# A change to a kernel

A Trainium2 kernel in Tile. Each change is traced through the code before it is run; then its result is given, and at the end why.

## The reference

~~~python
import numpy as np
import jax
import jax.numpy as jnp
def _softmax(x, axis=-1):
    return jax.nn.softmax(x, axis=axis)
def _gelu(x):
    return jax.nn.gelu(x, approximate=True)
def _silu(x):
    return jax.nn.silu(x)
def _sigmoid(x):
    return jax.nn.sigmoid(x)
def _layernorm(x, axis=-1, eps=1e-05):
    m = jnp.mean(x, axis=axis, keepdims=True)
    v = jnp.var(x, axis=axis, keepdims=True)
    return (x - m) / jnp.sqrt(v + eps)
def _scatter_add(tgt, idx, src, axis=0):
    return tgt.at[idx].add(src)
def _segment_sum(src, seg, n):
    return jax.ops.segment_sum(src, seg, n)
kernel_name = 'mk_xattn_ffn_d1_seqx_r4_0defcc'
def setup_inputs(seed: int=0):
    np.random.seed(seed)
    _w = jnp.asarray
    def _rec_inputs():
        import jax
        import jax.numpy as jnp
        _rk = jax.random.key(seed)
        x = 7.22e-05 + 1 * jax.random.normal(jax.random.fold_in(_rk, 1), (64, 128, 256), jnp.float32)
        _lenS = 128 - jax.random.randint(jax.random.fold_in(_rk, 7), (64,), 0, max(1, 128 // 4) + 1, jnp.int32)
        _lenS2 = 128 - jax.random.randint(jax.random.fold_in(_rk, 8), (64,), 0, max(1, 128 // 4) + 1, jnp.int32)
        _ctx_768P = jax.random.normal(jax.random.fold_in(_rk, 11), (64, 16, 192), jnp.float32)
        _ctx_768c = jax.random.dirichlet(jax.random.fold_in(_rk, 511), 0.3 * jnp.ones((16,), jnp.float32), (64, 128))
        _ctx_768t = jnp.einsum('bsk,bkd->bsd', _ctx_768c, _ctx_768P)
        _ctx_768t = _ctx_768t * jax.lax.rsqrt(jnp.mean(jnp.square(_ctx_768t)) + 1e-12) * 0.953939
        ctx_768 = -0.000191848 + 0.999787 * (_ctx_768t + 0.3 * jax.random.normal(jax.random.fold_in(_rk, 611), (64, 128, 192), jnp.float32))
        return (x, ctx_768)
    x, ctx_768 = _rec_inputs()
    def _L0_xattn_setup():
        import jax, jax.numpy as jnp
        import numpy as np
        HEADS = 16
        DIM_HEAD = 64
        QUERY_DIM = 256
        CONTEXT_DIM = 192
        INNER = HEADS * DIM_HEAD
        SCALE = DIM_HEAD ** (-0.5)
        key = jax.random.key(seed)
        ks = jax.random.split(key, 7)
        B, Sq, Skv = (4, 512, 512)
        x = jax.random.normal(ks[0], (B, Sq, QUERY_DIM), dtype=jnp.float32)
        context = jax.random.normal(ks[1], (B, Skv, CONTEXT_DIM), dtype=jnp.float32)
        w_q = jax.random.normal(ks[2], (QUERY_DIM, INNER), dtype=jnp.float32) / np.sqrt(QUERY_DIM)
        w_k = jax.random.normal(ks[3], (CONTEXT_DIM, INNER), dtype=jnp.float32) / np.sqrt(CONTEXT_DIM)
        w_v = jax.random.normal(ks[4], (CONTEXT_DIM, INNER), dtype=jnp.float32) / np.sqrt(CONTEXT_DIM)
        w_o = jax.random.normal(ks[5], (INNER, QUERY_DIM), dtype=jnp.float32) / np.sqrt(INNER)
        b_o = jax.random.normal(ks[6], (QUERY_DIM,), dtype=jnp.float32) * 0.02
        return {'x': x, 'context': context, 'w_q': w_q, 'w_k': w_k, 'w_v': w_v, 'w_o': w_o, 'b_o': b_o}
    _L0_xattn_all = _L0_xattn_setup()
    _L0_xattn_in = {k: v for k, v in _L0_xattn_all.items() if k in ('w_q', 'w_k', 'w_v', 'w_o', 'b_o')}
    del _L0_xattn_all
    def _L0_ffn_setup():
        import jax, jax.numpy as jnp
        import numpy as np
        B, T, D, H, E = (4, 512, 256, 512, 8)
        TOP_K = int(E * 0.25)
        key = jax.random.key(seed)
        ks = jax.random.split(key, 6)
        x = jax.random.normal(ks[0], (B, T, D), dtype=jnp.float32)
        gate = jax.random.normal(ks[1], (D, E), dtype=jnp.float32)
        W1 = jax.random.normal(ks[2], (E, D, H), dtype=jnp.float32) * D ** (-0.5)
        b1 = jnp.zeros((E, H), dtype=jnp.float32)
        W2 = jax.random.normal(ks[3], (E, H, D), dtype=jnp.float32) * H ** (-0.5)
        b2 = jnp.zeros((E, D), dtype=jnp.float32)
        return {'x': x, 'gate': gate, 'W1': W1, 'b1': b1, 'W2': W2, 'b2': b2}
    _L0_ffn_all = _L0_ffn_setup()
    _L0_ffn_in = {k: v for k, v in _L0_ffn_all.items() if k in ('gate', 'W1', 'b1', 'W2', 'b2')}
    del _L0_ffn_all
    return {'x': x, 'ctx_768': ctx_768, 'L0_xattn_w_q': _L0_xattn_in['w_q'], 'L0_xattn_w_k': _L0_xattn_in['w_k'], 'L0_xattn_w_v': _L0_xattn_in['w_v'], 'L0_xattn_w_o': _L0_xattn_in['w_o'], 'L0_xattn_b_o': _L0_xattn_in['b_o'], 'L0_ffn_gate': _L0_ffn_in['gate'], 'L0_ffn_W1': _L0_ffn_in['W1'], 'L0_ffn_b1': _L0_ffn_in['b1'], 'L0_ffn_W2': _L0_ffn_in['W2'], 'L0_ffn_b2': _L0_ffn_in['b2']}
def reference(x, ctx_768, L0_xattn_w_q, L0_xattn_w_k, L0_xattn_w_v, L0_xattn_w_o, L0_xattn_b_o, L0_ffn_gate, L0_ffn_W1, L0_ffn_b1, L0_ffn_W2, L0_ffn_b2):
    import jax
    import jax.numpy as jnp
    def _L0_xattn_ref(x, context, w_q, w_k, w_v, w_o, b_o):
        import jax, jax.numpy as jnp
        import numpy as np
        HEADS = 16
        DIM_HEAD = 64
        QUERY_DIM = 256
        CONTEXT_DIM = 192
        INNER = HEADS * DIM_HEAD
        SCALE = DIM_HEAD ** (-0.5)
        B, Sq, _ = x.shape
        Skv = context.shape[1]
        q = (x @ w_q).reshape(B, Sq, HEADS, DIM_HEAD).transpose(0, 2, 1, 3)
        k = (context @ w_k).reshape(B, Skv, HEADS, DIM_HEAD).transpose(0, 2, 1, 3)
        v = (context @ w_v).reshape(B, Skv, HEADS, DIM_HEAD).transpose(0, 2, 1, 3)
        sim = jnp.einsum('bhid,bhjd->bhij', q, k) * SCALE
        attn = jax.nn.softmax(sim, axis=-1)
        out = jnp.einsum('bhij,bhjd->bhid', attn, v)
        out = out.transpose(0, 2, 1, 3).reshape(B, Sq, INNER)
        return out @ w_o + b_o
    def _L0_ffn_ref(x, gate, W1, b1, W2, b2):
        import jax, jax.numpy as jnp
        import numpy as np
        B, T, D, H, E = (4, 512, 256, 512, 8)
        TOP_K = int(E * 0.25)
        raw_gate = jax.nn.softmax(jnp.einsum('btd,de->bte', x, gate), axis=-1)
        topk_scores, topk_idx = jax.lax.top_k(raw_gate, TOP_K)
        mask = jax.nn.one_hot(topk_idx, E, dtype=raw_gate.dtype).sum(axis=-2)
        gate_topk = mask * raw_gate
        gate_topk = gate_topk / jnp.maximum(gate_topk.sum(axis=-1, keepdims=True), 1e-12)
        h = jax.nn.relu(jnp.einsum('btd,edh->beth', x, W1) + b1[None, :, None, :])
        expert_out = jnp.einsum('beth,ehd->betd', h, W2) + b2[None, :, None, :]
        out = jnp.einsum('bte,betd->btd', gate_topk, expert_out)
        return out
    x = x + _L0_xattn_ref(_layernorm(x, axis=-1), ctx_768, L0_xattn_w_q, L0_xattn_w_k, L0_xattn_w_v, L0_xattn_w_o, L0_xattn_b_o)
    x = x + _L0_ffn_ref(_layernorm(x, axis=-1), L0_ffn_gate, L0_ffn_W1, L0_ffn_b1, L0_ffn_W2, L0_ffn_b2)
    return x
_drawn_inputs = setup_inputs
def setup_inputs(seed=0):
    import zlib
    import numpy as np
    out = dict(_drawn_inputs(seed))
    spreads = {'L0_ffn_b1': (0.0, 0.1), 'L0_ffn_b2': (0.0, 0.1)}
    factors = {}
    for name, (base, spread) in spreads.items():
        noise = np.random.default_rng([zlib.crc32(name.encode()), seed]).standard_normal(out[name].shape)
        drawn = base * np.exp(spread * noise) if base else spread * noise
        out[name] = jnp.asarray(drawn.astype(out[name].dtype))
    for name, factor in factors.items():
        out[name] = (out[name] * factor).astype(out[name].dtype)
    return out
~~~

## The kernel

This version passes the check below.

~~~python
from contextlib import ExitStack
import concourse.bass as bass
import concourse.tile as tile
from concourse import mybir
from concourse.bass import ts
from concourse.masks import make_identity
from concourse._compat import with_exitstack
F32 = mybir.dt.float32
FR = mybir.dt.float32r
BF = mybir.dt.bfloat16
I32 = mybir.dt.int32
AF = mybir.ActivationFunctionType
ALU = mybir.AluOpType
AX = mybir.AxisListType
PSUM = bass.MemoryType.PSUM
TB = 384
class Side:
    PAUSE = "pause"
    def __init__(self, pieces):
        self.pieces, self.stage, self.waits, self.done = pieces, None, False, False
    def step(self):
        got = next(self.pieces, None)
        self.waits = got == self.PAUSE
        if got is None:
            self.done = True
        elif isinstance(got, str) and not self.waits:
            self.stage = got
        return got
    def spare(self):
        if self.done or self.stage is not None or self.waits:
            return 0
        got = self.step()
        return got if isinstance(got, float) else 0
    def finish(self):
        while not self.done and self.stage is None:
            self.step()
    def run(self, stage):
        self.finish()
        assert self.stage == stage, (self.stage, stage)
        self.stage = None
        self.step()
@with_exitstack
def xattn_moe_kernel(
    ctx: ExitStack,
    tc: tile.TileContext,
    x: bass.AP,
    context: bass.AP,
    w_q: bass.AP,
    w_k: bass.AP,
    w_v: bass.AP,
    w_o: bass.AP,
    b_o: bass.AP,
    gate: bass.AP,
    W1: bass.AP,
    b1: bass.AP,
    W2: bass.AP,
    b2: bass.AP,
    out: bass.AP,
):
    nc = tc.nc
    P = 128
    B, S, D = x.shape
    C = context.shape[2]
    INNER = w_q.shape[1]
    DH = 64
    E, _, H = W1.shape
    G = 4
    NG = B // G
    T = G * S
    ND = D // P
    CB = C - P
    NI = INNER // P
    NH = H // P
    SCALE = DH ** -0.5
    EPS = 1e-5
    NTOK = B * S
    AHEAD = T + TB
    REG = NTOK - T + AHEAD
    NB = (2 * NTOK + E * (TB - 1)) // TB
    NBU = 2 * NTOK // TB + E // 2
    NBA = 7
    NT = TB // P
    assert NB % 2 == NBU % 2 and AHEAD % P == 0
    RW = D + E + 1
    TOK = D + E
    keep = ctx.enter_context(tc.tile_pool(name="keep", bufs=1))
    slots = nc.dram_tensor("slots", (E * REG + TB, RW), F32, kind="Internal").ap()
    ident = keep.tile([P, P], F32, name="ident")
    make_identity(nc, ident)
    b1T = keep.tile([P, NH, E], F32, name="b1T")
    free = keep.tile([P, E], F32, name="free")
    for e in range(E):
        nc.gpsimd.memset(free[:, e : e + 1], float(e * REG))
    empty = keep.tile([P, NT, RW], F32, name="empty")
    nc.gpsimd.memset(empty, 0.0)
    def empties():
        emptyi = keep.tile([P, NT], I32, name="emptyi")
        nc.gpsimd.iota(emptyi, pattern=[[P, NT]], base=NTOK, channel_multiplier=1)
        nc.vector.tensor_copy(empty[:, :, TOK], emptyi)
        nc.sync.dma_start(out=slots[E * REG :].rearrange("(i p) d -> p i d", p=P), in_=empty)
        nc.sync.dma_start(out=out[NTOK:].rearrange("(i p) d -> p i d", p=P), in_=empty[:, :, 0:D])
    small = ctx.enter_context(tc.tile_pool(name="small", bufs=2))
    rows = ctx.enter_context(tc.tile_pool(name="rows", bufs=1))
    order = keep.tile([P, G, E], F32, name="order")
    for e in range(E):
        nc.gpsimd.memset(order[:, :, e : e + 1], float(E - e))
    ones = keep.tile([P, P], BF, name="ones")
    nc.vector.memset(ones, 1.0)
    tri = keep.tile([P, P], BF, name="tri")
    nc.gpsimd.affine_select(
        out=tri, in_=ones, pattern=[[1, P]], compare_op=ALU.is_gt, fill=0.0, base=0, channel_multiplier=-1
    )
    toki = rows.tile([P, NG * G], I32, tag="nT", name="toki")
    nc.gpsimd.iota(toki, pattern=[[P, NG * G]], base=0, channel_multiplier=1)
    tok = keep.tile([P, NG * G], F32, name="tok")
    nc.vector.tensor_copy(tok, toki)
    half = keep.tile([P, G], F32, name="half")
    nc.gpsimd.memset(half, -0.5)
    QP = P // 4
    wg = keep.tile([P, ND, QP], F32, name="wg")
    nc.gpsimd.memset(wg, 0.0)
    def layernorm(xs, dst, name):
        mv = small.tile([P, G, 2], F32, tag="mv", name=f"mv_{name}")
        st = small.tile([P, G, 6], F32, tag="st", name=f"st_{name}")
        for t in range(G):
            nc.vector.bn_stats(st[:, t], xs[:, t, :])
            yield 0.35
        for t in range(G):
            nc.vector.bn_aggr(mv[:, t, :], st[:, t])
        yield 0.4
        rs = small.tile([P, G], F32, tag="rs", name=f"rs_{name}")
        nc.vector.tensor_scalar(rs, mv[:, :, 1], EPS, None, ALU.add)
        nc.gpsimd.tensor_tensor(rs, rs, half, ALU.pow)
        yield Side.PAUSE
        for t in range(G):
            nc.vector.tensor_scalar(
                dst[:, t, 0:D], xs[:, t, :], mv[:, t, 0:1], rs[:, t : t + 1], ALU.subtract, ALU.mult
            )
            yield 0.35
    def flat(p):
        return p.rearrange("p t s -> p (t s)")
    scaled = []
    def best(g, n, score, hot):
        m = small.tile([P, G], F32, tag="m", name=f"m{n}_{g}")
        nc.vector.tensor_reduce(m, score, AX.X, ALU.max)
        yield 0.23
        key = small.tile([P, G, E], F32, tag="key", name=f"key{n}_{g}")
        nc.vector.tensor_tensor(key, score, m.unsqueeze(2).to_broadcast([P, G, E]), ALU.is_equal)
        yield 0.23
        nc.vector.tensor_tensor(key, key, order, ALU.mult)
        yield 0.23
        km = small.tile([P, G], F32, tag="km", name=f"km{n}_{g}")
        nc.vector.tensor_reduce(km, key, AX.X, ALU.max)
        yield 0.23
        nc.vector.tensor_tensor(hot, key, km.unsqueeze(2).to_broadcast([P, G, E]), ALU.is_equal)
        yield 0.23
    def dispatch(g, xs):
        yield "out"
        nc.scalar.dma_start(
            out=out[g * T : (g + 1) * T].rearrange("(t p) d -> p t d", p=P), in_=xs
        )
        row = rows.tile([P, G, RW], F32, tag="row", name=f"row_{g}")
        yield from layernorm(xs, row, f"f{g}")
        nc.vector.tensor_copy(row[:, :, TOK], tok[:, ts(g, G)])
        yield "normalised"
        nT = rows.tile([P, ND, T], F32, tag="nT", name=f"nT_{g}")
        for c in range(ND):
            pt = ps_tr.tile([P, G, P], F32, tag="tr", name=f"np_{g}_{c}")
            for t in range(G):
                nc.tensor.transpose(pt[:, t, :], row[:, t, ts(c, P)], ident)
            (nc.scalar.copy if c == 0 else nc.vector.tensor_copy)(nT[:, c], flat(pt))
        yield "logits"
        pl = ps_mm.tile([P, T // 2], F32, tag="mm", name=f"pl_{g}")
        for h in range(2):
            for c in range(ND):
                nc.tensor.matmul(
                    pl[ts(2 * h + c, QP)], wg[:, c], nT[:, c, ts(h, T // 2)], start=True, stop=True
                )
        lg = nT[:, 0, 0 : T // 2]
        nc.scalar.copy(lg, pl)
        yield "turned"
        pg = ps_mm.tile([P, 2, P], F32, tag="mm", name=f"pg_{g}")
        for k in range(2):
            nc.tensor.transpose(pg[:, k], lg[:, ts(k, P)], ident)
        yield Side.PAUSE
        raw = small.tile([P, G, E], F32, tag="praw", name=f"praw_{g}")
        pgv = pg.rearrange("p k (h c e) -> p h k e c", h=2, c=ND)
        for h in range(2):
            nc.vector.tensor_reduce(raw[:, ts(h, 2)], pgv[:, h, :, 0:E], AX.X, ALU.add)
        yield 0.23
        m = small.tile([P, G], F32, tag="gm", name=f"gm_{g}")
        nc.vector.tensor_reduce(m, raw, AX.X, ALU.max)
        yield 0.23
        nc.vector.tensor_tensor(raw, raw, m.unsqueeze(2).to_broadcast([P, G, E]), ALU.subtract)
        yield "exp"
        nc.scalar.activation(raw, raw, AF.Exp)
        yield Side.PAUSE
        s = small.tile([P, G], F32, tag="gs", name=f"gs_{g}")
        nc.vector.tensor_reduce(s, raw, AX.X, ALU.add)
        yield 0.23
        nc.vector.reciprocal(s, s)
        yield 0.23
        nc.vector.tensor_tensor(raw, raw, s.unsqueeze(2).to_broadcast([P, G, E]), ALU.mult)
        yield 0.23
        hot1 = small.tile([P, G, E], F32, tag="hot1", name=f"hot1_{g}")
        yield from best(g, 1, raw, hot1)
        rest = small.tile([P, G, E], F32, tag="rest", name=f"rest_{g}")
        nc.vector.scalar_tensor_tensor(rest, hot1, -2.0, raw, ALU.mult, ALU.add)
        yield 0.23
        hot2 = small.tile([P, G, E], F32, tag="hot2", name=f"hot2_{g}")
        yield from best(g, 2, rest, hot2)
        both = small.tile([P, G + 1, E], BF, tag="both", name=f"both_{g}")
        nc.gpsimd.memset(both[:, G], 0.0)
        nc.vector.tensor_tensor(both[:, 0:G], hot1, hot2, ALU.add)
        yield "places"
        pr = ps_mm.tile([P, G + 1, E], F32, tag="mm", name=f"pr_{g}")
        nc.tensor.matmul(pr, tri, both, start=True, stop=False)
        for t in range(1, G + 1):
            last = t == G
            nc.tensor.matmul(pr[:, t:, :], ones, both[:, : G + 1 - t, :], start=False, stop=last)
        yield Side.PAUSE
        slot = small.tile([P, G, E], F32, tag="slot", name=f"slot_{g}")
        nc.vector.tensor_tensor(
            slot, pr[:, 0:G, :], free.unsqueeze(1).to_broadcast([P, G, E]), ALU.add
        )
        nc.vector.tensor_tensor(free, pr[:, G, :], free, ALU.add)
        yield 0.3
        sel = small.tile([P, 2, G], F32, tag="sel", name=f"sel_{g}")
        nc.vector.tensor_tensor(raw, raw, both[:, 0:G], ALU.mult)
        nc.vector.tensor_tensor(hot1, hot1, slot, ALU.mult)
        yield 0.23
        nc.vector.tensor_reduce(s, raw, AX.X, ALU.add)
        nc.vector.tensor_reduce(sel[:, 0], hot1, AX.X, ALU.add)
        yield 0.23
        nc.vector.tensor_scalar(s, s, 1e-12, None, ALU.max)
        nc.vector.tensor_tensor(hot2, hot2, slot, ALU.mult)
        yield 0.23
        nc.vector.reciprocal(s, s)
        nc.vector.tensor_reduce(sel[:, 1], hot2, AX.X, ALU.add)
        yield 0.23
        nc.vector.tensor_tensor(
            row[:, :, D : D + E], raw, s.unsqueeze(2).to_broadcast([P, G, E]), ALU.mult
        )
        idx = small.tile([P, 2, G], I32, tag="idx", name=f"idx_{g}")
        nc.vector.tensor_copy(idx, sel)
        for k in range(2 * G):
            if k % 3 == 0 or g == NG - 1:
                yield "scatter"
            t, n = divmod(k, 2)
            with tc.issue_after(scaled[-1]):
                d = nc.gpsimd.indirect_dma_start(
                    out=slots,
                    out_offset=bass.IndirectOffsetOnAxis(ap=idx[:, n, t : t + 1], axis=0),
                    in_=row[:, t, :],
                    in_offset=None,
                )
            tc.add_to_no_dep_group("dispatch", d.ins)
            tc.declare_no_dep(d.ins, group="dispatch", reason="each token and choice has its own slot")
            if g >= NG - 2:
                tc.add_to_no_dep_group("last", d.ins)
            if g == NG - 2:
                tc.declare_no_dep(d.ins, group="fill", reason="the empty slots are behind this group's")
    ps_mm = ctx.enter_context(tc.tile_pool(name="ps_mm", bufs=4, space=PSUM))
    ps_tr = ctx.enter_context(tc.tile_pool(name="ps_tr", bufs=2, space=PSUM))
    NK = -(-NTOK // TB)
    def numbered(meta, pattern, base, name):
        i = meta.tile([P] + [n for _, n in pattern], I32, tag="numbers", name=f"{name}i")
        nc.gpsimd.iota(i, pattern=pattern, base=base, channel_multiplier=0)
        f = meta.tile([P] + [n for _, n in pattern], F32, name=name)
        nc.vector.tensor_copy(f, i)
        return f
    def schedule(meta, n, count, begin, name):
        blk = numbered(meta, [[1, n], [0, E + 1]], 0, f"blk{name}")
        cum = meta.tile([P, E + 1], F32, name=f"cum{name}")
        nc.vector.memset(cum[:, 0:1], 0.0)
        nc.vector.tensor_copy(cum[:, 1:], count)
        yield 0.3
        for e in range(1, E):
            nc.vector.tensor_tensor(cum[:, e + 1 : e + 2], cum[:, e + 1 : e + 2], cum[:, e : e + 1], ALU.add)
            yield 0.2
        ge = meta.tile([P, n, E + 1], F32, name=f"ge{name}")
        nc.vector.tensor_tensor(ge, blk, cum.unsqueeze(1).to_broadcast([P, n, E + 1]), ALU.is_ge)
        yield 0.3
        hot = meta.tile([P, n, E], F32, name=f"hot{name}")
        nc.vector.tensor_tensor(hot, ge[:, :, 0:E], ge[:, :, 1:], ALU.subtract)
        shift = meta.tile([P, E], F32, name=f"shift{name}")
        nc.vector.scalar_tensor_tensor(shift, cum[:, 0:E], -float(TB), begin, ALU.mult, ALU.add)
        yield 0.3
        first = meta.tile([P, n, E], F32, name=f"first{name}")
        nc.vector.scalar_tensor_tensor(
            first, blk[:, :, 0:E], float(TB), shift.unsqueeze(1).to_broadcast([P, n, E]), ALU.mult, ALU.add
        )
        yield 0.3
        nc.vector.tensor_tensor(first, first, hot, ALU.mult)
        yield 0.3
        nos = meta.tile([P, 2, n], F32, name=f"nos{name}")
        nc.vector.tensor_reduce(nos[:, 0, :], first, AX.X, ALU.add)
        nc.vector.tensor_reduce(nos[:, 1, :], ge[:, :, 1:E], AX.X, ALU.add)
        yield 0.3
        nc.vector.scalar_tensor_tensor(
            nos[:, 0, :], ge[:, :, E], float(E * REG), nos[:, 0, :], ALU.mult, ALU.add
        )
        nosi = meta.tile([P, 2, n], I32, name=f"nosi{name}")
        nc.vector.tensor_copy(nosi, nos)
        plan[name] = hot, nosi
    def multiples(meta, base, op, name):
        lim = numbered(meta, [[REG, E], [TB, NK]], base, f"lim{name}")
        nc.vector.tensor_tensor(lim, lim, free.unsqueeze(2).to_broadcast([P, E, NK]), op)
        count = meta.tile([P, E], F32, name=f"count{name}")
        nc.vector.tensor_reduce(count, lim, AX.X, ALU.add)
        return count
    def full():
        plan["start"] = numbered(keep, [[REG, E]], 0, "start")
        yield Side.PAUSE
        count = multiples(keep, TB, ALU.is_le, "A")
        yield Side.PAUSE
        yield from schedule(keep, NBA, count, plan["start"], "A")
    plan = {}
    def prefill():
        freei = keep.tile([P, E], I32, name="freei")
        nc.vector.tensor_copy(freei, free)
        for e in range(E):
            r = nc.sync.value_load(freei[0:1, e : e + 1], min_val=e * REG, max_val=e * REG + NTOK - T)
            to = slots[bass.ds(r, AHEAD), :].rearrange("(i p) d -> p i d", p=P)
            for i in range(0, AHEAD // P, NT):
                n = min(NT, AHEAD // P - i)
                d = nc.sync.dma_start(out=to[:, i : i + n], in_=empty[:, 0:n])
                tc.add_to_no_dep_group("fill", d.ins)
                tc.declare_no_dep(d.ins, group="fill", reason="each expert has its own region, and each part its slots")
    def rest(meta):
        done = meta.tile([P, E], F32, name="done")
        nc.vector.tensor_reduce(done, plan["A"][0].rearrange("p n e -> p e n"), AX.X, ALU.add)
        count = multiples(meta, 0, ALU.is_lt, "B")
        total = meta.tile([P, 1], F32, name="total")
        nc.vector.tensor_reduce(total, count, AX.X, ALU.add)
        plan["used"] = meta.tile([P, 1], I32, name="used")
        nc.vector.tensor_copy(plan["used"], total)
        nc.vector.tensor_tensor(count, count, done, ALU.subtract)
        begin = meta.tile([P, E], F32, name="begin")
        nc.vector.scalar_tensor_tensor(begin, done, float(TB), plan["start"], ALU.mult, ALU.add)
        for _ in schedule(meta, NB - NBA, count, begin, "B"):
            pass
    def of(b, what):
        hot, nosi = plan["A" if b < NBA else "B"]
        return (hot if what == "hot" else nosi), (b if b < NBA else b - NBA)
    behind = []
    def numbers(b):
        nosi, k = of(b, "nosi")
        r = nc.sync.value_load(nosi[0:1, 0, k : k + 1], min_val=0, max_val=E * REG)
        e = nc.sync.value_load(nosi[0:1, 1, k : k + 1], min_val=0, max_val=E - 1)
        return r, e
    def fetch(b):
        with tc.issue_after(behind[-1]) if behind else ExitStack():
            r, e = numbers(b)
        w1 = wpool.tile([P, ND, H], F32, tag="w1", name=f"w1_{b}")
        nc.sync.dma_start(
            out=w1,
            in_=W1[bass.ds(e, 1)].rearrange("o (c p) h -> p (o c) h", p=P),
        )
        xb = bpool.tile([P, NT, RW], F32, tag="xb", name=f"xb_{b}")
        d = nc.sync.dma_start(out=xb, in_=slots[bass.ds(r, TB), :].rearrange("(p i) d -> p i d", i=NT))
        if b < NBA:
            tc.declare_no_dep(d.ins, group="last", reason="full blocks end before the last groups' slots")
            tc.declare_no_dep(d.ins, group="fill", reason="full blocks end before the empty slots")
        behind.append(d.ins)
        return xb, w1, e
    def fetch_second(b, e):
        w2 = wpool.tile([P, NH, D], F32, tag="w2", name=f"w2_{b}")
        nc.sync.dma_start(
            out=w2,
            in_=W2[bass.ds(e, 1)].rearrange("o (c p) d -> p (o c) d", p=P),
        )
        bb = wpool.tile([P, D], F32, tag="bb", name=f"bb_{b}", bufs=3)
        nc.sync.dma_start(out=bb, in_=b2[bass.ds(e, 1)].rearrange("o d -> (o d)").partition_broadcast(P))
        return w2, bb
    def split(hi, lo, src):
        nc.scalar.copy(hi, src)
        nc.vector.tensor_tensor(lo, src, hi.bitcast(F32), ALU.subtract)
    def prepare_first(b, xb, w1):
        x_hi = bpool.tile([P, ND, TB], FR, tag="x_hi", name=f"bx_hi_{b}")
        x_lo = bpool.tile([P, ND, TB], FR, tag="x_lo", name=f"bx_lo_{b}")
        w_hi = wpool.tile([P, ND, H], FR, tag="w1_hi", name=f"w1_hi_{b}")
        w_lo = wpool.tile([P, ND, H], FR, tag="w1_lo", name=f"w1_lo_{b}")
        bias = bpool.tile([P, NH], F32, tag="bias", name=f"bias_{b}")
        gt = bpool.tile([P, NT], F32, tag="gt", bufs=4, name=f"gt_{b}")
        tk = bpool.tile([P, NT], I32, tag="tk", bufs=4, name=f"tk_{b}")
        def parts():
            for c in range(ND):
                pt = ps_tr.tile([P, TB], F32, tag="tr", name=f"bxp_{b}_{c}")
                for t in range(NT):
                    nc.tensor.transpose(pt[:, ts(t, P)], xb[:, t, ts(c, P)], ident)
                split(x_hi[:, c], x_lo[:, c], pt)
                split(w_hi[:, c], w_lo[:, c], w1[:, c])
                if c == 0:
                    hot, k = of(b, "hot")
                    bs = bpool.tile([P, NH, E], F32, tag="bs", name=f"bs_{b}")
                    nc.vector.tensor_tensor(
                        bs, b1T, hot[:, k].unsqueeze(1).to_broadcast([P, NH, E]), ALU.mult
                    )
                    nc.vector.tensor_reduce(bias, bs, AX.X, ALU.add)
                if c == 1:
                    hot, k = of(b, "hot")
                    gs = bpool.tile([P, NT, E], F32, tag="gs", name=f"gs_{b}")
                    nc.vector.tensor_tensor(
                        gs, xb[:, :, D : D + E], hot[:, k].unsqueeze(1).to_broadcast([P, NT, E]), ALU.mult
                    )
                    nc.vector.tensor_reduce(gt, gs, AX.X, ALU.add)
                    nc.vector.tensor_copy(tk, xb[:, :, TOK])
                yield
        return (x_hi, x_lo, w_hi, w_lo, bias), (gt, tk), parts()
    def prepare_second(b, w2):
        w_hi = wpool.tile([P, NH, D], FR, tag="w2_hi", name=f"w2_hi_{b}")
        w_lo = wpool.tile([P, NH, D], FR, tag="w2_lo", name=f"w2_lo_{b}")
        def parts():
            for c in range(ND):
                half = ts(c, NH // ND)
                split(w_hi[:, half], w_lo[:, half], w2[:, half])
                yield
        return (w_hi, w_lo), parts()
    def first_layer(b, n, x_hi, x_lo, w_hi, w_lo, bias):
        ph = ps_mm.tile([P, TB], F32, tag="mm", name=f"ph_{b}_{n}")
        for c in range(ND):
            terms = [(w_hi, x_hi), (w_hi, x_lo), (w_lo, x_hi)]
            for k, (w, a) in enumerate(terms):
                nc.tensor.matmul(
                    ph, w[:, c, ts(n, P)], a[:, c], start=(c + k == 0), stop=(c == ND - 1 and k == 2)
                )
        h = hp.tile([P, TB], F32, tag="h", name=f"h_{b}_{n}")
        nc.scalar.activation(h, ph, AF.Relu, bias=bias[:, n : n + 1])
        h_hi = hp.tile([P, TB], FR, tag=f"h_hi{n}", name=f"h_hi_{b}_{n}")
        nc.scalar.activation(h_hi, ph, AF.Relu, bias=bias[:, n : n + 1])
        h_lo = hp.tile([P, TB], FR, tag=f"h_lo{n}", name=f"h_lo_{b}_{n}")
        nc.vector.tensor_tensor(h_lo, h, h_hi.bitcast(F32), ALU.subtract)
        return h_hi, h_lo
    def second_layer(b, t, hs, bb, w_hi, w_lo, gt, tk):
        y = bpool.tile([P, D], F32, tag="y", name=f"y_{b}_{t}", bufs=3)
        pool, tag = (ps_y, "y") if t < 2 else (ps_mm, "mm")
        py = pool.tile([P, D], F32, tag=tag, name=f"py_{b}_{t}")
        for n in range(NH):
            h_hi, h_lo = hs[n]
            terms = [(h_hi, w_hi), (h_hi, w_lo), (h_lo, w_hi)]
            for k, (a, w) in enumerate(terms):
                nc.tensor.matmul(
                    py, a[:, ts(t, P)], w[:, n], start=(n + k == 0), stop=(n == NH - 1 and k == 2)
                )
        nc.vector.tensor_tensor(y, py, bb, ALU.add)
        nc.gpsimd.tensor_tensor(y, y, gt[:, t : t + 1].to_broadcast([P, D]), ALU.mult)
        d = nc.gpsimd.indirect_dma_start(
            out=out,
            out_offset=bass.IndirectOffsetOnAxis(ap=tk[:, t : t + 1], axis=0),
            in_=y,
            in_offset=None,
            compute_op=ALU.add,
        )
        tc.add_to_no_dep_group(f"combine{b}", d.ins)
        tc.declare_no_dep(d.ins, group=f"combine{b}", reason="an expert has a token once")
    def experts(begin, end):
        behind.clear()
        got = {b: fetch(b) for b in range(begin, begin + 2)}
        w2, bb = fetch_second(begin, got[begin][2])
        first, gated, parts = prepare_first(begin, *got[begin][:2])
        yield
        for _ in parts:
            yield
        pend = None
        for b in range(begin, end):
            got.pop(b)
            if b + 2 < end:
                got[b + 2] = fetch(b + 2)
            second, parts2 = prepare_second(b, w2)
            if b + 1 < end:
                following, gated2, parts = prepare_first(b + 1, *got[b + 1][:2])
            hs = []
            for n in range(NH):
                hs.append(first_layer(b, n, *first))
                next(parts if n < ND else parts2, None)
                if pend is not None and n > 0:
                    second_layer(pend[0], n - 1, *pend[1:])
                yield
            pend = (b, hs, bb) + second + gated
            if b + 1 < end:
                w2, bb = fetch_second(b + 1, got[b + 1][2])
            first, gated = following, gated2
        for t in range(NT):
            second_layer(pend[0], t, *pend[1:])
    with ExitStack() as ctx1:
        const = ctx1.enter_context(tc.tile_pool(name="const", bufs=1))
        xpool = ctx1.enter_context(tc.tile_pool(name="xpool", bufs=2))
        one = ctx1.enter_context(tc.tile_pool(name="one", bufs=1))
        two = ctx1.enter_context(tc.tile_pool(name="two", bufs=2))
        early = ctx1.enter_context(ExitStack())
        inputs = early.enter_context(tc.tile_pool(name="inputs", bufs=1, side="right"))
        inputs2 = early.enter_context(tc.tile_pool(name="inputs2", bufs=2, side="right"))
        ps_sc = early.enter_context(tc.tile_pool(name="ps_sc", bufs=1, space=PSUM))
        AB = 2
        def load_x(g):
            xs = xpool.tile([P, G, D], F32, tag="x", name=f"x_{g}")
            nc.sync.dma_start(out=xs, in_=x[g * G : (g + 1) * G].rearrange("b p d -> p b d"))
            return xs
        def load_context(g):
            cs = inputs.tile([P, G, 2 * P], F32, tag="ctx", name=f"ctx_{g}")
            src = context[g * G : (g + 1) * G].rearrange("b p d -> p b d")
            nc.sync.dma_start(out=cs[:, :, 0:C], in_=src)
            nc.sync.dma_start(out=cs[:, :, C : C + CB], in_=src[:, :, P:C])
            return cs
        def halves(dst_hi, dst_lo, src, scale=1.0):
            nc.scalar.mul(dst_hi, src, scale)
            nc.vector.scalar_tensor_tensor(dst_lo, src, scale, dst_hi.bitcast(F32), ALU.mult, ALU.subtract)
        def weights(n, parts, scale=1.0):
            hi = inputs.tile([P, 2, INNER], FR, name=f"w{n}_hi")
            lo = inputs.tile([P, 2, INNER], FR, name=f"w{n}_lo")
            def columns():
                for k in range(2):
                    cols = ts(k, INNER // 2)
                    raw = two.tile([P, 2, INNER // 2], F32, tag="at", bufs=AB, name=f"w{n}_{k}")
                    for r, c, src in parts:
                        nc.sync.dma_start(out=raw[r, c], in_=src[:, cols])
                    yield
                    halves(hi[:, :, cols], lo[:, :, cols], raw, scale)
                    yield
            return (hi, lo), columns()
        def query_weights():
            return weights("q", [(slice(0, P), c, w_q[ts(c, P)]) for c in range(ND)], SCALE)
        def context_weights(n, w):
            lower, upper = slice(0, CB), slice(CB, P)
            return weights(n, [(slice(0, P), 0, w[0:P]), (lower, 1, w[P:C]), (upper, 1, w[P:C])])
        def output_weights():
            hi = const.tile([P, NI, D], FR, name="wo_hi")
            lo = const.tile([P, NI, D], FR, name="wo_lo")
            wov = w_o.rearrange("(c p) n -> p c n", p=P)
            for c in range(2):
                raw = two.tile([P, NI // 2, D], F32, tag="at", bufs=AB, name=f"wo_{c}")
                nc.sync.dma_start(out=raw, in_=wov[:, ts(c, NI // 2)])
                halves(hi[:, ts(c, NI // 2)], lo[:, ts(c, NI // 2)], raw)
            return hi, lo
        def first_bias():
            b1r = const.tile([E * NH, P], F32, name="b1r")
            nc.sync.dma_start(out=b1r, in_=b1.rearrange("e (c p) -> (e c) p", p=P))
            b1p = ps_mm.tile([P, E, NH], F32, tag="mm", name="b1p")
            nc.tensor.transpose(b1p.rearrange("p e n -> p (e n)"), b1r, ident[: E * NH, : E * NH])
            nc.vector.tensor_copy(b1T, b1p.rearrange("p e n -> p n e"))
        turned = []
        def context_side(g):
            cs = cin.pop(g)
            pt = ps_tr.tile([P, G, P], F32, tag="tr", name=f"cap_{g}")
            for t in range(G):
                nc.tensor.transpose(pt[:, t, :], cs[:, t, 0:P], ident)
            a_hi = inputs2.tile([P, T], FR, tag="ca_hi", name=f"ca_hi_{g}")
            nc.scalar.copy(a_hi, flat(pt))
            a_lo = inputs2.tile([P, T], FR, tag="ca_lo", name=f"ca_lo_{g}")
            nc.vector.tensor_tensor(a_lo, flat(pt), a_hi.bitcast(F32), ALU.subtract)
            pt = ps_tr.tile([P, G, P], F32, tag="tr", name=f"cbp_{g}")
            for t in range(G):
                nc.tensor.transpose(pt[:, t, :], cs[:, t, P : 2 * P], ident)
            b = inputs2.tile([P, T], FR, tag="cb", name=f"cb_{g}")
            turned.append(nc.scalar.copy(b, flat(pt)).ins)
            nc.vector.tensor_tensor(b[CB:P], flat(pt)[CB:P], b.bitcast(F32)[CB:P], ALU.subtract)
            return a_hi, a_lo, b
        def normalised(g):
            xn = inputs.tile([P, G, D], F32, tag="xn", name=f"xn_{g}")
            return xn, Side(layernorm(xin[g], xn, f"a{g}"))
        def add_bias(g):
            with tc.issue_after(scaled[-1]):
                nc.gpsimd.tensor_tensor(xin[g], xin[g], bo.unsqueeze(1).to_broadcast([P, G, D]), ALU.add)
        def query_side(g, xn):
            hi = inputs.tile([P, ND, T], FR, tag="x_hi", name=f"x_hi_{g}")
            lo = inputs.tile([P, ND, T], FR, tag="x_lo", name=f"x_lo_{g}")
            def parts():
                for c in range(ND):
                    pt = ps_tr.tile([P, G, P], F32, tag="tr", name=f"xp_{g}_{c}")
                    for t in range(G):
                        nc.tensor.transpose(pt[:, t, :], xn[:, t, ts(c, P)], ident)
                    turned.append(nc.scalar.copy(hi[:, c], flat(pt)).ins)
                    nc.vector.tensor_tensor(lo[:, c], flat(pt), hi[:, c].bitcast(F32), ALU.subtract)
                    yield
            return (hi, lo), parts()
        def context_terms(c, w, cols_c, cols_w):
            a_hi, a_lo, b = c
            hi, lo = w
            return [
                (a_hi[:, cols_c], hi[:, 0, cols_w]),
                (a_lo[:, cols_c], hi[:, 0, cols_w]),
                (a_hi[:, cols_c], lo[:, 0, cols_w]),
                (b[:, cols_c], hi[:, 1, cols_w]),
                (b[0:CB, cols_c], lo[0:CB, 1, cols_w]),
            ]
        def values(g, n, t, c):
            u = n * G + t
            v = one.tile([P, 512], F32, tag=f"v{n}{t}", name=f"v_{g}_{n}_{t}")
            pv = ps_mm.tile([P, 512], F32, tag="mm", name=f"pv_{g}_{u}")
            terms = context_terms(c, wv, ts(t, P), ts(n, 512))
            for k, (a, w) in enumerate(terms):
                nc.tensor.matmul(pv, a, w, start=(k == 0), stop=(k == len(terms) - 1))
            if t%2==1:
                nc.vector.tensor_copy(v, pv)
            else:
                nc.scalar.copy(v, pv)
            vs[n, t] = v
        def project_queries(g, i, xT):
            hi, lo = xT
            pq = ps_mm.tile([P, T], F32, tag="mm", name=f"pq_{g}_{i}")
            terms = []
            for k in range(ND):
                terms += [
                    (wq_hi[:, k, ts(i, P)], hi[:, k]),
                    (wq_hi[:, k, ts(i, P)], lo[:, k]),
                    (wq_lo[:, k, ts(i, P)], hi[:, k]),
                ]
            for k, (w, a) in enumerate(terms):
                nc.tensor.matmul(pq, w, a, start=(k == 0), stop=(k == len(terms) - 1))
            q = inputs2.tile([P, 2, T], FR, tag="q", bufs=QB, name=f"q_{g}_{i}")
            nc.scalar.copy(q[:, 0], pq)
            nc.vector.tensor_tensor(q[:, 1], pq, q.bitcast(F32)[:, 0], ALU.subtract)
            qs = []
            for h in range(2):
                qs.append(inputs2.tile([P, T], FR, tag=f"qs{h}", bufs=SB, name=f"qs_{g}_{i}_{h}"))
                for u in range(2):
                    nc.sync.dma_start(out=qs[h].bitcast(F32)[ts(u, DH)], in_=q.bitcast(F32)[ts(h, DH), u])
            return qs
        def project_keys(g, i, c):
            pk = ps_mm.tile([P, T], F32, tag="mm", name=f"pk_{g}_{i}")
            terms = context_terms(c, wk, slice(0, T), ts(i, P))
            for k, (a, w) in enumerate(terms):
                nc.tensor.matmul(pk, w, a, start=(k == 0), stop=(k == len(terms) - 1))
            pkt = pk.rearrange("p (t k) -> p t k", k=S)
            k = inputs2.tile([P, G, 2, S], FR, tag="k", bufs=QB, name=f"k_{g}_{i}")
            nc.scalar.copy(k[:, :, 0], pkt)
            nc.vector.tensor_tensor(k[:, :, 1], pkt, k.bitcast(F32)[:, :, 0], ALU.subtract)
            ks = []
            for h in range(2):
                ks.append(inputs2.tile([P, G, 2, S], FR, tag=f"ks{h}", bufs=SB + 1, name=f"ks_{g}_{i}_{h}"))
                for u in range(2):
                    nc.sync.dma_start(out=ks[h].bitcast(F32)[ts(u, DH)], in_=k.bitcast(F32)[ts(h, DH)])
            return ks
        def scores(g, i, h, qs, ks):
            if h == 0:
                at[g * NI + i] = two.tile([P, 2, G, S], F32, tag="at", bufs=AB, name=f"at_{g}_{i}")
                sums[g * NI + i] = small.tile([P, 2, G], F32, tag="sm", name=f"sm_{g}_{i}")
            a = at[g * NI + i][:, h]
            sc = ps_sc.tile([P, G, 2, S], F32, tag="sc", name=f"sc_{g}_{i}_{h}")
            for t in range(G):
                nc.tensor.matmul(
                    sc[:, t].rearrange("p u k -> p (u k)"),
                    qs[h][:, ts(t, P)],
                    ks[h][:, t].rearrange("p u k -> p (u k)"),
                    start=True,
                    stop=True,
                )
            nc.scalar.copy(a, sc[:, :, 1])
            mx = small.tile([P, G], F32, tag="mx", name=f"mx_{g}_{i}_{h}")
            nc.vector.tensor_tensor(a, sc[:, :, 0], a, ALU.add)
            nc.vector.tensor_reduce(mx, a, AX.X, ALU.max, negate=True)
            return mx
        def weights_of(g, i, h, mx):
            a, sm = at[g * NI + i], sums[g * NI + i]
            for t in range(G):
                nc.scalar.activation(
                    a[:, h, t], a[:, h, t], AF.Exp, bias=mx[:, t : t + 1], accum_out=sm[:, h, t : t + 1]
                )
        def scale(g, i, h):
            a, sm = at[g * NI + i], sums[g * NI + i]
            rc = small.tile([P, G], F32, tag="rc", name=f"rc_{g}_{i}_{h}")
            nc.vector.reciprocal(rc, sm[:, h])
            d = nc.gpsimd.tensor_tensor(a[:, h], a[:, h], rc.unsqueeze(2).to_broadcast([P, G, S]), ALU.mult)
            scaled.append(d.ins)
        def turn(g, i, at):
            aT = []
            for h in range(2):
                pt = ps_tr.tile([P, G, S], F32, tag="tr", name=f"atp_{g}_{i}_{h}")
                for t in range(G):
                    nc.tensor.transpose(pt[:, t, :], at[:, h, t], ident)
                a = two.tile([P, G, S], F32, tag="aT", name=f"aT_{g}_{i}_{h}")
                turned.append(nc.scalar.copy(a, pt).ins)
                aT.append(a)
            return aT
        def mix(g, i, aT):
            col = i * P % 512
            po = ps_mm.tile([P, T], F32, tag="mm", name=f"av_{g}_{i}")
            for t in range(G):
                for h in range(2):
                    nc.tensor.matmul(
                        po[ts(h, DH), ts(t, P)],
                        vs[i * P // 512, t][:, col + h * DH : col + (h + 1) * DH],
                        aT[h][:, t, :],
                        start=True,
                        stop=True,
                    )
            hi = one.tile([P, T], FR, tag=f"o_hi{i % NO}", name=f"o_hi_{g}_{i}")
            nc.scalar.copy(hi, po)
            lo = one.tile([P, T], FR, tag=f"o_lo{i % NO}", name=f"o_lo_{g}_{i}")
            nc.vector.tensor_tensor(lo, po, hi.bitcast(F32), ALU.subtract)
            return hi, lo
        outputs = {}
        NO = 2
        def project(g, t, oT):
            po, first = outputs.get((g, t), (None, 0))
            for i in range(first, len(oT)):
                if i % NO == 0:
                    po = ps_mm.tile([P, D], F32, tag="mm", name=f"po_{g}_{t}_{i}")
                hi, lo = oT[i]
                terms = [(hi, wo_hi), (hi, wo_lo), (lo, wo_hi)]
                for k, (a, w) in enumerate(terms):
                    nc.tensor.matmul(
                        po, a[:, ts(t, P)], w[:, i], start=(i % NO + k == 0), stop=(i % NO == NO - 1 and k == 2)
                    )
                if i % NO == NO - 1:
                    nc.vector.tensor_tensor(xin[g][:, t, :], po, xin[g][:, t, :], ALU.add)
            outputs[g, t] = po, len(oT)
        NJ = NG * NI
        cT, xT, vs, qk, keys, at, sums = {}, {}, {}, {}, {}, {}, {}
        QB, SB = 2, 2
        wk, wk_parts = context_weights("k", w_k)
        wv, wv_parts = context_weights("v", w_v)
        (wq_hi, wq_lo), wq_parts = query_weights()
        with tc.manual_schedule():
            cin = {0: load_context(0)}
            next(wk_parts)
            next(wv_parts)
            xin = {0: load_x(0)}
            next(wq_parts)
            cT[0] = context_side(0)
            next(wk_parts)
            next(wv_parts)
            xn, norm = normalised(0)
            norm.finish()
            ks = [project_keys(0, i, cT[0]) for i in range(2)]
            next(wq_parts)
            for t in range(G):
                values(0, 0, t, cT[0])
            xT[0], parts = query_side(0, xn)
            for _ in parts:
                pass
            for i in range(2):
                qk[i] = project_queries(0, i, xT[0]), ks[i]
            bo = const.tile([P, D], F32, name="bo")
            nc.sync.dma_start(out=bo, in_=b_o.partition_broadcast(P))
        for parts in (wk_parts, wq_parts, wv_parts):
            for _ in parts:
                pass
        for i in range(2):
            qs, ks = qk.pop(i)
            for h in range(2):
                weights_of(0, i, h, scores(0, i, h, qs, ks))
                if (i, h) != (1, 0):
                    scale(0, i, h)
        add_bias(0)
        qk[2] = project_queries(0, 2, xT[0]), project_keys(0, 2, cT[0])
        keys[3] = project_keys(0, 3, cT[0])
        wo_hi, wo_lo = output_weights()
        first_bias()
        cin[1] = load_context(1)
        nc.sync.dma_start(out=wg[:, :, 0:E], in_=gate.rearrange("(c p) e -> p c e", p=P))
        empties()
        oT = []
        routing = norm = Side(iter(()))
        def spare(time):
            while time > 0:
                left = time
                for side in (routing, norm):
                    time -= side.spare()
                if time == left:
                    break
            for side in (routing, norm):
                side.waits = False
        ctx2 = ExitStack()
        ctx2.enter_context(tc.manual_schedule(engines={mybir.EngineType.PE, mybir.EngineType.Activation, mybir.EngineType.DVE}))
        for j in range(NJ):
            if j == NJ:
                ctx2.close()
            g, i = divmod(j, NI)
            g2 = (j - 1) // NI
            more = g + 1 < NG
            route = routing.run if j >= NI else lambda stage: None
            spare([1.5,1.5][i % 2])
            if j + 1 < NJ:
                scale(*divmod(j + 1, NI), 0)
            if j + 3 < NJ:
                g3, i3 = divmod(j + 3, NI)
                qk[j + 3] = project_queries(g3, i3, xT[g3]), keys.pop(j + 3)
            if j + 4 < NJ:
                g3, i3 = divmod(j + 4, NI)
                keys[j + 4] = project_keys(g3, i3, cT[g3])
            if i == 4:
                route("exp")
            if i == 7:
                route("scatter")
            if i % NO == 0 and j > 0:
                for t in range(2):
                    project(g2, t, oT)
            spare([0.4,0][i % 2])
            aT = turn(g, i, at.pop(j))
            if j + 2 < NJ:
                qs, ks = qk.pop(j + 2)
                mx = scores(*divmod(j + 2, NI), 0, qs, ks)
            if i == 4 and more:
                norm.finish()
                xT[g + 1], parts = query_side(g + 1, xn)
                for _ in parts:
                    pass
            if 0 < j < NJ - 1:
                weights_of(*divmod(j + 1, NI), 1, mxb)
            if i % NO == 0 and j > 0:
                for t in range(2, G):
                    project(g2, t, oT)
                if i == 0:
                    routing = Side(dispatch(g2, xin.pop(g2)))
                    routing.finish()
                    oT = []
            if i == 2:
                route("normalised")
            spare([1.0,1.0][i % 2])
            if 0 < j < NJ - 1:
                scale(*divmod(j + 1, NI), 1)
            if i < G:
                values(g, 1, i, cT[g])
            elif more:
                values(g + 1, 0, i - G, cT[g + 1])
            if g == 0 and i == 2:
                cT[1] = context_side(1)
            if i == 6 and g + 2 < NG:
                cT[g + 2] = context_side(g + 2)
            oT.append(mix(g, i, aT))
            if i == 2:
                route("logits")
            if i == 3:
                route("turned")
            if i == 5:
                route("places")
            spare([0.6, 0.6][i % 2])
            if j + 2 < NJ:
                mxb = scores(*divmod(j + 2, NI), 1, qs, ks)
                weights_of(*divmod(j + 2, NI), 0, mx)
            if i == 0 and j > 0:
                routing.run("out")
            if i > 5:
                route("scatter")
            if more:
                if i == 1:
                    xin[g + 1] = load_x(g + 1)
                elif i == 2:
                    xn, norm = normalised(g + 1)
                elif i == 4:
                    add_bias(g + 1)
                    if g + 2 < NG:
                        cin[g + 2] = load_context(g + 2)
            if not more and i == 1:
                norm = Side(full())
            if not more and i == 6:
                routing.finish()
                prefill()
            if not more and i == 5:
                norm.finish()
                early.close()
                wpool = ctx.enter_context(tc.tile_pool(name="wpool", bufs=2, side="right"))
                bpool = ctx.enter_context(tc.tile_pool(name="bpool", bufs=2, side="right"))
                hp = ctx.enter_context(tc.tile_pool(name="hp", bufs=2, side="right"))
                ps_y = ctx.enter_context(tc.tile_pool(name="ps_y", bufs=2, space=PSUM))
                work = experts(0, NBU)
                next(work)
            if not more and i > 5:
                next(work)
                next(work)
        if NJ >= NJ:
            ctx2.close()
        for t in range(G):
            project(NG - 1, t, oT)
        routing = Side(dispatch(NG - 1, xin.pop(NG - 1)))
        routing.run("out")
        routing.finish()
    meta = ctx.enter_context(tc.tile_pool(name="meta", bufs=1))
    for n, _ in enumerate(work):
        if routing.stage and n not in (4,):
            routing.run(routing.stage)
            routing.finish()
        if n == 8:
            rest(meta)
    used = nc.values_load(plan["used"][0:1, 0:1], min_val=0, max_val=NB)
    for b in range(NBU, NB, 2):
        with tc.If(used > b):
            for _ in experts(b, min(b + 2, NB)):
                pass
_INS = [
    "x", "ctx_768", "L0_xattn_w_q", "L0_xattn_w_k", "L0_xattn_w_v", "L0_xattn_w_o", "L0_xattn_b_o",
    "L0_ffn_gate", "L0_ffn_W1", "L0_ffn_b1", "L0_ffn_W2", "L0_ffn_b2",
]
def kernel(**inputs):
    import numpy as _np
    import concourse.bacc as _bacc
    import concourse.tile as _tile
    from concourse import mybir as _mybir
    from concourse.bass_utils import run_bass_kernel_spmd as _run
    nc = _bacc.Bacc("TRN2", target_bir_lowering=False, num_devices=1)
    arrays, args = {}, []
    for name in _INS:
        a = _np.ascontiguousarray(inputs[name])
        arrays[f"in_{name}_dram"] = a
        args.append(nc.dram_tensor(f"in_{name}_dram", a.shape, _mybir.dt.from_np(a.dtype), kind="ExternalInput").ap())
    b, s, d = inputs["x"].shape
    args.append(nc.dram_tensor("out_dram", (b * s + TB, d), _mybir.dt.float32, kind="ExternalOutput").ap())
    with _tile.TileContext(nc) as tc:
        xattn_moe_kernel(tc, *args)
    r = _run(nc, [arrays], core_ids=[0])
    return r.results[0]["out_dram"][: b * s].reshape(b, s, d)
~~~

## The check

Each version is built for the chip and then run in the instruction-level simulator with its race detector on. The run must end, and the outputs must be finite and agree with the reference within bounds. A version can fail by a data race, a semaphore race, a deadlock, NaN or inf, wrong values, a read of memory that it has not written, or a refusal by the build. The simulator fills memory that was never written with NaN and refuses most reads of bytes that still belong to an earlier tile. Tile gives a tile its slot at its first write; tiles of one tag take their slots in the order in which the code first writes them, while other ready work may be reordered; a deadlock over slots is found when the kernel is built. The race detector takes semaphore waits and drains, with what follows from them, as order. Queue order serves between TensorE's matmuls and transposes, except in the row-tile case below; on another engine it does not order a compute instruction's write after an earlier compute instruction's read, whatever the distance. It also counts as data races, when nothing orders them, two engines on one PSUM bank and 32-partition quadrant, reads included; two matmuls from different row tiles of one tiling mode into one bank and quadrant; and two Pool instructions in which different Q7 cores both read or both write the same 16 partitions, the cores being counted from each operand's start partition. A wait on an engine's compute instruction covers its earlier compute instructions. Most reads of SBUF or PSUM bytes last written under another tensor's name are refused, padding included.

## Change 1, to the kernel above

~~~diff
--- before.py
+++ after.py
@@ -327,6 +327,7 @@
                 d = nc.sync.dma_start(out=to[:, i : i + n], in_=empty[:, 0:n])
                 tc.add_to_no_dep_group("fill", d.ins)
                 tc.declare_no_dep(d.ins, group="fill", reason="each expert has its own region, and each part its slots")
+            yield
     def rest(meta):
         done = meta.tile([P, E], F32, name="done")
         nc.vector.tensor_reduce(done, plan["A"][0].rearrange("p n e -> p e n"), AX.X, ALU.add)
@@ -847,7 +848,8 @@
                 norm = Side(full())
             if not more and i == 6:
                 routing.finish()
-                prefill()
+                fills = prefill()
+                next(fills)
             if not more and i == 5:
                 norm.finish()
                 early.close()
@@ -869,7 +871,8 @@
         routing.finish()
     meta = ctx.enter_context(tc.tile_pool(name="meta", bufs=1))
     for n, _ in enumerate(work):
-        if routing.stage and n not in (4,):
+        next(fills, None)
+        if routing.stage and (n < 4 or n == 5 or n > 7):
             routing.run(routing.stage)
             routing.finish()
         if n == 8:
~~~

### Trace

1. The hunks, in order.
- Hunk 1 adds `yield` at the end of the `for e` body of `prefill`, which makes it a generator. It touches `freei`, `empty` and the DRAM tensor `slots`.
- Hunk 2 runs `next(fills)` once at `i == 6` of the last group, so only the `freei` copy and expert 0's fill are traced there.
- Hunk 3 adds `next(fills, None)` to each trip of the `work` loop, and routing now skips n = 4, 6, 7 instead of only 4.

2. Constants: NTOK = 8192, T = 512, AHEAD = 896, NG = 16, NB = 19448 // 384 = 50, NBU = 42 + 4 = 46, NBA = 7. Each fill is 7 row tiles, written in DMAs of 3, 3 and 1.

3. Do all eight fills get traced, with the right start? Expert 0 is traced at i = 6, and experts 1 to 7 at n = 0 to 6. `freei` is copied once, in the first `next`, after group 14's `free` update, which came with "places" at i = 5. Dispatch 15 updates `free` later but not `freei`. The maximum is e·REG + 7680 + 896, which equals (e+1)·REG, so the bounds hold. `empty` lives in `keep` and stays alive.

4. Stages of `dispatch(15)`. After `run("out")` and `finish()` the stage is "normalised".
- n = 0 runs "normalised", n = 1 "logits", n = 2 "turned", n = 3 "exp".
- The run at n = 3 continues up to `yield "places"`.
- Old code: n = 4 is skipped, n = 5 runs "places", and scatter k = 0..7 run at n = 6..13.
- New code: n = 5 runs "places", n = 6 and 7 are skipped, and scatter k = 0..7 run at n = 8..15.

With `g == NG - 1`, a `yield "scatter"` stands before every k, so "places" traces no scatter DMA.

5. Can a fill land on top of group 15's rows? The fills write `slots` from `freei[e]`, which is exactly where group 15 scatters. The last fill is traced at n = 6 and the first scatter at n = 8, so every scatter comes later in trace order. Only `g == NG - 2` declares no dependence on "fill". Group 15's scatters therefore keep the write-after-write edge on `slots` and wait for the fills. The skip of n = 6 and 7 secures this order.

6. Where do the fetches fall? The generator has 1 + 2 yields of preamble, then 4 per block.
- `next(work)` is called once at i = 5, twice at i = 6 and twice at i = 7. This consumes the preamble and yields 0 and 1 of block 0.
- n = 0 and 1 finish block 0, and block b begins at n = 4b − 2, where it traces `fetch(b + 2)`.
- fetch(3) is at n = 2, fetch(4) at 6, fetch(5) at 10, fetch(6) at 14 and fetch(7) at 18.

7. Does the first "B" block see all its slots? fetch(7) has no `declare_no_dep`, and it is traced at n = 18, after the last scatter at n = 15 and `rest(meta)` at n = 8. It orders behind the scatters and the fills. `rest` reads `free`, whose last update is at n = 5, three trips earlier.

8. Fills now come after some "A" fetches, and fetch(5) and fetch(6) interleave with scatters. Is there an overlap?
- A fill traced after fetch(3) keeps a write-after-read edge unless the declaration removes it.
- `full()` counts multiples from `free` as of groups up to 13, and `norm.finish()` at i = 5 follows. Those blocks end at or below `freei[e]`, and fills and group 15's slots start at or above it.
- A spare "A" block reads `slots[E * REG :]`, written by `empties()`.

The byte ranges are disjoint in either case.

9. Can the extra edges close a cycle? A fill may wait on group 14's scatters or on an earlier fetch, and a scatter may wait on fills. Each edge points to an earlier traced instruction.
- `issue_after(behind[-1])` also points backward.
- The fills take no pool slot.
- `row_15` (bufs = 1) and `idx` have no later tile of their tag.
- `pg_15` ("mm") is read inside n = 2's `finish`, and `pr_15` inside n = 5's, as before.

No slot is held longer in a way that another tile waits for.

10. Output order. Combines read `tk` and add into `out`, and group 15's `out` store is traced before the loop. Combine order is unchanged. The seven moved `value_load`s on SP now interleave with the fetch loads. Each fill register is live for three DMAs only. The register allocator's code is not printed, so no finding rests on it.

11. Weighing. No fault was found. The riskiest new access is the fill of expert 7 at n = 6, against group 15's scatter into the same rows. It is closed by `(n < 4 or n == 5 or n > 7)`, which holds the first scatter until n = 8, with the dependence intact because `if g == NG - 2:` limits the exemption. The second risk, fetch(7), has two trips to spare after the last scatter. The version is expected to pass.

Verdict before the run: it passes the check (chance of passing: 88 in 100).

### Result

The version passed the check.

## Why change 1 passed

A near version gave wrong values:

~~~text
output 0 (64, 128, 256): relative error 4.944e-02 (under 2e-2 is asked for); farthest at (60, 53, 205): -1.460307240486145 for -4.5127787590026855
~~~

From that version to this one:

~~~diff
--- before.py
+++ after.py
@@ -872,7 +872,6 @@
     meta = ctx.enter_context(tc.tile_pool(name="meta", bufs=1))
     for n, _ in enumerate(work):
-        if n % 2 == 0:
-            next(fills, None)
-        if routing.stage and n not in (4,):
+        next(fills, None)
+        if routing.stage and (n < 4 or n == 5 or n > 7):
             routing.run(routing.stage)
             routing.finish()
~~~

The weak place is the fill of `empty` into `slots` from `freei[e]`, the rows where group 15 scatters. The rule comes from the code: every fill must be traced before group 15's first scatter. Among scatters only `if g == NG - 2:` waives the "fill" dependence, so Tile orders these writes as traced, and the later one wins.

Here `next(fills, None)` runs on every trip. Experts 1 to 7 are filled at n = 0 to 6, and scatters k = 0..7 follow at n = 8..15.

The near version had `if n % 2 == 0:`, which put experts 5, 6 and 7 at n = 8, 10 and 12, while `n not in (4,)` put the scatters at n = 6..13. Those fills overwrote rows already scattered with zero gates and token numbers from `NTOK` up, so tokens lost an expert's term and the values stayed finite. The farthest element, (60, 53, 205), lies in batch 60: group 15, t = 0, scattered by k = 0 and 1 at n = 6 and 7, before all three late fills. The message names no expert; one of these three is likely.

The unchanged kernel was protected by `prefill()` tracing all eight fills at `i == 6`.

On a chip. No chip run of this version is shown, and a pass in the simulator leaves that open.

The trace in hindsight. Step 5 decided it: last fill at n = 6, first scatter at n = 8.

Steps 5 and 11 miscredit the line: "The skip of n = 6 and 7 secures this order". `next(fills, None)` precedes routing within a trip, so expert 7's fill would precede a scatter at n = 6 too (not run); the skip adds margin.

Step 3: "came with "places" at i = 5"; the `free` add follows a `Side.PAUSE` and is traced at i = 6, still before `freei`.

Step 5: "Only `g == NG - 2` declares"; `fetch` for `b < NBA` and `prefill` do too.

Steps 5 and 7 rested on unprinted dependence tracking; step 8 holds with or without its edge, since the rows are disjoint. The pass settles that and step 10's register doubt, in the simulator.

To carry over. When a block that pre-fills a buffer becomes a generator paced by a loop, count the trip of its last piece against the trip of the first real write into the same rows, including the order within one trip. Where the dependence between fill and write is kept, a late fill that is traced before the read is still ordered, so it shows as finite wrong values rather than a race.
